# A change to a kernel

A Trainium2 kernel in raw Bass. Each change is traced through the code before it is run; then its result is given, and at the end why.

## The inputs

From the reference program:

~~~python
kernel_name = 'mk_decoder_postln_d2_seqx_r8_8e0897'
~~~

The reference program's inputs, by name, type and shape:

~~~text
x: float32 [4, 256, 256]
ctx_512: float32 [4, 512, 64]
L0_attn_Wq: float32 [256, 256]
L0_attn_Wk: float32 [256, 256]
L0_attn_Wv: float32 [256, 256]
L0_attn_Wo: float32 [256, 256]
L0_xattn_Wq: float32 [2048, 256]
L0_xattn_w_kc_q: float32 [16, 128, 192]
L0_xattn_w_kc_kv: float32 [16, 128, 64]
L0_xattn_W_qr: float32 [16, 192, 64]
L0_xattn_W_kr: float32 [16, 64, 64]
L0_xattn_Wo: float32 [256, 2048]
L0_ffn_gate_w: float32 [8, 256]
L0_ffn_w13: float32 [8, 512, 256]
L0_ffn_w2: float32 [8, 256, 256]
L0_ffn_sw1: float32 [256, 256]
L0_ffn_sw2: float32 [256, 256]
L0_ffn_sw3: float32 [256, 256]
L0_ffn_expert_bias: float32 [8]
L1_attn_w_qkv: float32 [768, 256]
L1_attn_q_norm_w: float32 [256]
L1_attn_k_norm_w: float32 [256]
L1_attn_w_o: float32 [256, 256]
L1_xattn_Wq: float32 [2048, 256]
L1_xattn_w_kc_q: float32 [16, 128, 192]
L1_xattn_w_kc_kv: float32 [16, 128, 64]
L1_xattn_W_qr: float32 [16, 192, 64]
L1_xattn_W_kr: float32 [16, 64, 64]
L1_xattn_Wo: float32 [256, 2048]
L1_ffn_gate_w: float32 [32, 256]
L1_ffn_Wg: float32 [32, 256, 96]
L1_ffn_Wu: float32 [32, 256, 96]
L1_ffn_Wd: float32 [32, 96, 256]
L1_ffn_cWg: float32 [16, 256, 128]
L1_ffn_cWu: float32 [16, 256, 128]
L1_ffn_cWd: float32 [16, 128, 256]
~~~

## The kernel

This version passes the check below. Parts that the changes do not touch are left out, as marked.

~~~python
from contextlib import ExitStack
import numpy as np
# ... lines 3 to 8 stand in the diff
ALU = mybir.AluOpType
ACT = mybir.ActivationFunctionType
AX = mybir.AxisListType
P = 128
B, S, D = 4, 256, 256
NT = B * S // P
DC = D // P
# ... lines 16 to 19 left out
UNITS = B * NPAIR * 2 * 2
E0, HID = 8, 256
BLK, QB = 32, 8
NH1, HD1, WIN = 16, 16, 128
E1, I1, C1, IC1 = 32, 96, 16, 128
HB = (E1 * I1 + C1 * IC1) // 512
LN_EPS, RMS_EPS = 1e-5, 1e-6
STAGES = 6
DEV = []
# ... lines 29 to 42 stand in the diff
        ident = at(16, P)
        identb = at(16.5, P, BF16)
        small = at(17, 7 * 256)
        KV = at(24, B * KC * 2 * DK, pattern="p (n c d) -> p n c d", c=2, d=DK)
        KVT = at(32, B * L, pattern="p (b l) -> p b l", b=B)
        QT = at(40, NPAIR * B * S, pattern="p (g s) -> p g s", g=NPAIR)
        PW = at(72, NPAIR * D, pattern="p (g n) -> p g n", g=NPAIR)
        PR = [at(80 + 2 * i, L) for i in range(4)]
        PT = [at(88 + 8 * i, 4 * 2 * S, pattern="p (k h s) -> p k h s", k=KC, h=2) for i in range(2)]
        AR = 104
        cols = [0]
        def col(n):
            cols[0] += n
            return small[:, cols[0] - n:cols[0]]
        stats, aggr = col(6), col(2 * NT).rearrange("p (t c) -> p t c", c=2)
        vareps, rstd, mhalf = col(NT), col(NT), col(1)
        nmax, esum, rinv = col(8), col(8), col(8)
        ld = {}
        def load(eng, name, dst, src):
            ld[name] = sem("ld_" + name) if name not in ld else ld[name]
            eng.dma_start(dst, src).then_inc(ld[name], 16)
        def declare(*names):
            for n in names:
                ld[n] = sem("ld_" + n)
        declare("x", "xT", "a0qk", "a0v", "a0o", "kv", "kvtab", "ident", "x0fold", "x0proj")
        s_identb = sem("identb_ready")
        s_const = sem("const_ready")
        o_ready, y_added, var_ready, rstd_ready = sem("out_ready"), sem("y_added"), sem("var_ready"), sem("rstd_ready")
        xn_ready, xTp_ready, xT_ready = sem("xn_ready"), sem("xTp_ready"), sem("xT_ready")
        dve_step, act_step, pool_step = sem("dve_step"), sem("act_step"), sem("pool_step")
# ... lines 73 to 77 left out
        a0_qk, a0_qk_ev, a0_v, a0_v_ev = sem("a0_qk"), sem("a0_qk_ev"), sem("a0_v"), sem("a0_v_ev")
        a0_s, a0_max, a0_exp, a0_nrm = sem("a0_scores"), sem("a0_max"), sem("a0_exp"), sem("a0_normed")
        a0_t, a0_t_ev, a0_av, a0_o_ev = sem("a0_probsT"), sem("a0_probsT_ev"), sem("a0_av"), sem("a0_out_ev")
        kv_rot, kvt_mm, kvt_ev = sem("kv_rotated"), sem("kvT_psum"), sem("kvT_ready")
        fold_mm, fold_ev = sem("fold_psum"), sem("fold_ready")
        x_q, x_qev, x_rope = sem("q_psum"), sem("q_ready"), sem("q_rotated")
        x_s, x_max, x_exp, x_nrm = sem("scores"), sem("neg_max"), sem("probs"), sem("probs_normed")
        x_rec, x_t, x_tev_a, x_tev_d = sem("sum_recip"), sem("probsT_psum"), sem("probsT_even"), sem("probsT_odd")
        x_pv, x_ctx = sem("context_psum"), sem("context_ready")
        s_out = sem("out_stored")
        raw_ld = [sem(f"raw_loaded{i}") for i in range(3)]
        q_a, q_c, q_d = sem("q_exponents"), sem("q_rounded"), sem("q_clipped")
        declare("sw", "sw2", "gate", "route", "a1w", "a1tab", "a1n", "x1proj", "x1fold", "x1q", "x1tab")
        f_log, f_sig, f_hot = sem("f_logits"), sem("f_scores"), sem("f_onehots")
        f_wt, f_wt_ev = sem("f_wT_psum"), sem("f_wT_ready")
        f_up, f_silu, f_sh = sem("f_shared_psum"), sem("f_shared_silu"), sem("f_shared_ready")
        f_mr, f_mr_ev, f_qt, f_qt_ev = sem("f_mask_psum"), sem("f_mask_ready"), sem("f_tokT_psum"), sem("f_tokT_ready")
        f_qm, f_h, f_hs, f_hh = sem("f_masked_ready"), sem("f_hidden_psum"), sem("f_hidden_silu"), sem("f_hidden_ready")
        f_ht, f_ht_ev, f_hm = sem("f_hidT_psum"), sem("f_hidT_ready"), sem("f_hid_masked")
        a1_qkv, a1_sq, a1_v, a1_rs = sem("a1_qkv"), sem("a1_squares"), sem("a1_values"), sem("a1_rms")
        a1_qh, a1_ra, a1_qp, a1_tp, a1_tev = sem("a1_scaled"), sem("a1_cos"), sem("a1_rotated"), sem("a1_qkT"), sem("a1_qkT_ready")
        a1_pad, a1_s, a1_mx, a1_ex = sem("a1_padding"), sem("a1_scores"), sem("a1_neg_max"), sem("a1_probs")
        a1_sm, a1_rc, a1_nm, a1_t = sem("a1_masked"), sem("a1_recip"), sem("a1_normed"), sem("a1_probsT")
        a1_te_d, a1_te_a, a1_pv = sem("a1_probsT_first"), sem("a1_probsT_second"), sem("a1_pv")
# ... lines 102 to 107 stand in the diff
        wv0 = at(AR + 4, DC * D, pattern="p (c n) -> p c n", c=DC)
        wo0 = at(AR + 6, DC * D, pattern="p (c n) -> p c n", c=DC)
        qk = at(40, NT * 512, pattern="p (t n) -> p t n", t=NT)
        vT = at(56, DC * B * S, pattern="p (c s) -> p c s", c=DC)
        oT0 = at(64, DC * B * S, pattern="p (c s) -> p c s", c=DC)
        A0 = [at(80 + 2 * i, DC * D, pattern="p (m f) -> p m f", m=DC) for i in range(2)]
        AT0 = [at(84 + 2 * i, DC * D, pattern="p (c e) -> p c e", c=DC) for i in range(2)]
        a0nm, a0sum, a0rec = (col(2 * B).rearrange("p (b m) -> p b m", m=2) for _ in range(3))
# ... lines 116 to 128 left out
        kvraw = at(AR + 88, B * KC * DK, pattern="p (n d) -> p n d", d=DK)
        kvtmp = at(AR + 92, B * KC * DK, pattern="p (n d) -> p n d", d=DK)
# ... lines 131 to 140 left out
        mrow = at(40, 2 * E0 * B * S, BF16, "p (m s) -> p m s", m=2 * E0)
        q8 = at(72, 2 * NT * D, BF16, "p (s t d) -> p s t d", s=4, t=4)
        qT8 = at(94, 2 * DC * B * S, BF16, "p (s c t) -> p s c t", s=4, c=DC)
        shT = at(86, 2 * B * S, pattern="p (m s) -> p m s", m=2)
        QM = [at(160 + 16 * i, E0 * DC * 512, BF16, "p (e c s) -> p e c s", e=E0, c=DC) for i in range(2)]
        HM = [at(kb, E0 * DC * 512, BF16, "p (e c s) -> p e c s", e=E0, c=DC) for kb in (112, 160, 176, 136)]
# ... lines 147 to 150 left out
        gate0, gate1 = col(DC * E0).rearrange("p (c e) -> p c e", c=DC), col(DC * E1).rearrange("p (c e) -> p c e", c=DC)
        iota, bias0 = col(E1), col(E0)
        blkP, blkS = ([col(16) for _ in range(2)] for _ in range(2))
        blkC, blkN = ([col(8).bitcast(BF16) for _ in range(2)] for _ in range(2))
        score0, choice0 = (col(NT * E0).rearrange("p (t e) -> p t e", e=E0) for _ in range(2))
        max0 = col(NT * 8).rearrange("p (t e) -> p t e", e=8)
        idx0 = col(NT * 8).bitcast(U32).rearrange("p (t e) -> p t e", e=8)
# ... lines 158 to 168 left out
        qT1 = at(40, 4 * B * S, pattern="p (c s) -> p c s", c=4)
        kT1 = at(56, 4 * B * S, pattern="p (c s) -> p c s", c=4)
# ... lines 171 to 180 left out
        aT1 = at(94, DC * B * S, pattern="p (c s) -> p c s", c=DC)
        ss1, sse1, rs1 = (col(2 * NT).rearrange("p (t a) -> p t a", a=2) for _ in range(3))
        mhalf2 = col(2)
        mx1, es1, rc1 = ([col(4) for _ in range(3)] for _ in range(3))
        SC1 = float(1.0 / np.sqrt(HD1))
        U1 = 12 * B
# ... lines 187 to 193 left out
        AQ = at(164, DC * H * DQ, pattern="p (c n) -> p c n", c=DC)
        qtab = at(128, 2 * 3 * S, pattern="p (v c s) -> p v c s", v=2, c=3)
        QR = [at(80 + 12 * i, 3 * 2 * 512, pattern="p (c v s) -> p c v s", c=3, v=2) for i in range(2)]
        BLOCKS = [(4 * I1, 4 * k) for k in range(E1 // 4)] + [(4 * IC1, 4 * k) for k in range(C1 // 4)]
        NB = len(BLOCKS)
# ... lines 199 to 211 stand in the diff
            load(sp, "xT", XT, a["xT"])
            load(sp, "a0qk", wqk, a["a0_wqk"])
            load(sp, "a0v", wv0, a["a0_wv"])
            load(sp, "x", X, a["x"])
            load(sp, "ident", ident, a["ident"])
# ... lines 217 to 260 left out
            if STAGES > 3:
                sp.wait_ge(a1_qkv, NT)
                load(sp, "x1tab", qtab, a["x1_tab"])
                if STAGES < 6:
                    return fin()
                for n in range(2 * NB):
                    w, k = BLOCKS[n % NB][0], n % NB
                    if n == 0:
# ... lines 269 to 275 stand in the diff
                sp.wait_ge(xn_ready, NT * (STAGES - 1) + t + 1)
                sp.dma_start(out[:, t, :], X[:, t, :]).then_inc(s_out, 16)
            sp.wait_ge(s_out, 16 * NT)
        @block.tensor
        def _(pe):
            def output_and_layernorm(n, product, ready=None):
                last = n == STAGES - 1
                def transposes(t):
                    g = NT * n + t
                    pe.wait_ge(xn_ready, g + 1)
                    if g >= 2:
                        pe.wait_ge(xT_ready, g - 1)
                    for c in range(DC):
                        mm = pe.transpose(ps[4 + t % 2][:, c * P:(c + 1) * P], X[:, t, c * P:(c + 1) * P], ident)
                    mm.then_inc(xTp_ready, 1)
                for t in range(NT):
                    g = NT * n + t
                    if g >= 2:
                        pe.wait_ge(y_added, g - 1)
                    product(t, ps[2 + t % 2][:, 0:D]).then_inc(o_ready, 1)
                    if t >= 2 and not last:
                        transposes(t - 2)
                if not last:
                    transposes(NT - 2)
                    transposes(NT - 1)
            def channel_attention():
                pe.wait_ge(ld["xT"], 16)
                pe.wait_ge(ld["a0qk"], 16)
                for t in range(NT):
                    if t >= 2:
                        pe.wait_ge(a0_qk_ev, t - 1)
                    for c in range(DC):
                        mm = pe.matmul(ps[t % 2][:, :], XT[:, c, t * P:(t + 1) * P], wqk[:, c, :],
# ... lines 309 to 311 left out
                for k in range(4):
# ... lines 313 to 315 left out
                    for c in range(DC):
                        mm = pe.matmul(ps[2 + k % 2][:, :], wv0[:, c, m * P:(m + 1) * P],
                                       XT[:, c, h * 512:(h + 1) * 512], start=c == 0, stop=c == DC - 1)
# ... lines 319 to 337 left out
                def attend(b):
# ... lines 339 to 343 left out
                    for m in range(DC):
                        for c in range(DC):
                            mm = pe.matmul(ps[b % 2][:, m * D:(m + 1) * D], AT0[b % 2][:, c, m * P:(m + 1) * P],
                                           vT[:, c, b * S:(b + 1) * S], start=c == 0, stop=c == DC - 1)
# ... lines 348 to 351 left out
                for b in range(B):
                    probs_transposed(b)
                    if b + 2 < B:
# ... lines 355 to 363 left out
            def context_transposed():
                pe.wait_ge(kv_rot, 2)
                for b in range(B):
# ... lines 367 to 372 left out
            def fold_layer0():
# ... lines 374 to 380 left out
                pe.wait_ge(kvt_ev, B)
# ... lines 382 to 415 left out
            def queries_layer0():
                for half in range(2):
                    pe.wait_ge(xT_ready, NT * 0 + 4 * half + 4)
# ... lines 419 to 428 left out
            def cross_attention(lay):
                u0, g0 = UNITS * lay, UNITS // 4 * lay
                for i in range(UNITS + 6):
                    if i < UNITS:
                        g, qt, hh = i // 4, i // 2 % 2, i % 2
                        b, p = g // NPAIR, g % NPAIR
                        if i == 0:
                            pe.wait_ge(x_qev, 16 * lay + 16)
                            pe.wait_ge(kvt_ev, B)
# ... lines 438 to 462 left out
            def cross_attention_out(lay):
                def product(t, bank):
                    pe.wait_ge(x_ctx, UNITS // 4 * lay + NPAIR * (t // 2 + 1))
# ... lines 466 to 469 left out
            def experts_layer0():
                pe.wait_ge(xT_ready, 2 * NT)
# ... lines 472 to 562 left out
            def window_attention():
# ... lines 564 to 573 left out
                for t in range(NT):
                    pe.wait_ge(xT_ready, 2 * NT + t + 1)
# ... lines 576 to 598 left out
                for n in range(U1 + 6):
                    if n < U1:
# ... lines 601 to 607 left out
                        rows = slice(32 * i, 32 * i + HD1)
                        if kind == 0:
                            for c in range(4):
                                mm = pe.matmul(ps[n % 3][:, c * P:(c + 1) * P], qT1[rows, c, b * S:b * S + P],
                                               kT1[rows, c, b * S:b * S + P], start=True, stop=True)
                        else:
                            for c in range(2):
                                cc = 2 * (kind - 1) + c
                                mm = pe.matmul(ps[n % 3][:, c * S:(c + 1) * S], qT1[rows, cc, b * S + P:(b + 1) * S],
                                               kT1[rows, cc, b * S:(b + 1) * S], start=True, stop=True)
# ... lines 618 to 654 left out
                batch_out(B - 1)
# ... lines 656 to 660 left out
            def fold_layer1():
# ... lines 662 to 667 left out
                pe.wait_ge(a1_at_ev, B)
                pe.wait_ge(a1_ao, B)
                fold_outputs(bank, kckv_1, wo_1)
                pe.wait_ge(ld["x1fold"], 32)
                for g in range(NPAIR // 2):
                    for v in range(2):
                        dst, r = bank(), slice(64 * v, 64 * v + 64)
# ... lines 675 to 688 left out
            def queries_layer1():
                def narrow(k):
                    p = k % NPAIR
                    pe.wait_ge(x_rope, 3 * k + 3)
                    if k == 0:
                        pe.wait_ge(xT_ready, 4 * NT)
# ... lines 695 to 700 left out
                    for v in range(2):
                        for hh in range(2):
                            r = slice(64 * hh, 64 * hh + 64)
                            mm = pe.matmul(dst[r, :], W2[r, v, p, 1, :], src[r, 1, v, :], start=False, stop=v == 1)
                    mm.then_inc(x_q2, 1)
                for k in range(16):
                    half, p = k // NPAIR, k % NPAIR
                    if p == 0:
                        pe.wait_ge(xT_ready, 3 * NT + 4 * half + 4)
                    if k == 0:
                        pe.wait_ge(fold_ev, FOLDS0 + FOLDS1)
                    for ch in range(3):
# ... lines 713 to 715 left out
                        for c in range(DC):
                            mm = pe.matmul(ps[q % 4][:, :], AQ[:, c, (3 * p + ch) * P:(3 * p + ch + 1) * P],
                                           XT[:, c, half * 512:(half + 1) * 512], start=c == 0, stop=c == DC - 1)
                        mm.then_inc(x_q1, 1)
# ... lines 720 to 722 left out
            def experts_layer1():
                pe.wait_ge(xT_ready, 5 * NT)
                for t in range(NT):
                    for c in range(DC):
                        mm = pe.matmul(ps[6][:, t * E1:(t + 1) * E1], XT[:, c, t * P:(t + 1) * P], gate1[:, c, :],
                                       start=c == 0, stop=c == DC - 1)
                mm.then_inc(e_log, 1)
                for w in range(UF + 2):
# ... lines 731 to 745 stand in the diff
                        wd = BLOCKS[j // 4 % NB][0]
                        pe.wait_ge(e_a, j + 1)
                        if j >= 2:
                            pe.wait_ge(e_t_ev, j - 1)
                        for c in range(wd // P):
                            mm = pe.transpose(ps[4 + j % 2][:, c * P:(c + 1) * P], ab1[j % 2][:, c * P:(c + 1) * P], ident)
                        mm.then_inc(e_t, 1)
                    j = w - 2
# ... lines 754 to 760 stand in the diff
                            pe.wait_ge(e_sig, 1)
                        if j == 4 * NB:
# ... lines 763 to 770 stand in the diff
            context_transposed()
            fold_layer0()
            output_and_layernorm(0, channel_attention_out)
            if STAGES == 1:
                return
            queries_layer0()
            cross_attention(0)
            output_and_layernorm(1, cross_attention_out(0))
# ... lines 779 to 781 left out
            output_and_layernorm(2, experts_layer0_out)
# ... lines 783 to 785 left out
            output_and_layernorm(3, window_attention_out)
# ... lines 787 to 791 left out
            output_and_layernorm(4, cross_attention_out(1))
# ... lines 793 to 796 left out
        def _(dve):
            def step(ins):
                link(dve, dve_step, "dve", ins)
            def output_and_layernorm(n):
                def normalise(t):
                    g = NT * n + t
                    dve.wait_ge(rstd_ready, g + 1)
                    dve.tensor_scalar(X[:, t, :], X[:, t, :], aggr[:, t, 0:1], rstd[:, t:t + 1],
                                      ALU.subtract, ALU.mult).then_inc(xn_ready, 1)
                for t in range(NT):
                    g = NT * n + t
                    if g == 0:
                        dve.wait_ge(ld["x"], 16)
                    dve.wait_ge(o_ready, g + 1)
                    dve.tensor_tensor(X[:, t, :], ps[2 + t % 2][:, 0:D], X[:, t, :], ALU.add).then_inc(y_added, 1)
                    dve.wait_ge(y_added, g + 1)
                    step(dve.bn_stats(stats, X[:, t, :]))
                    dve.bn_aggr(aggr[:, t, :], stats).then_inc(var_ready, 1)
                    dve.wait_ge(var_ready, g + 1)
                    if t >= 1:
                        normalise(t - 1)
                normalise(NT - 1)
            def channel_attention():
# ... lines 820 to 822 left out
                def neg_max(b):
# ... lines 824 to 826 left out
                    dve.tensor_scalar(a0nm[:, b, :], a0nm[:, b, :], SC0, None, ALU.mult).then_inc(a0_max, 1)
                neg_max(0)
                neg_max(1)
                for b in range(B):
                    dve.wait_ge(a0_exp, b + 1)
                    step(dve.reciprocal(a0rec[:, b, :], a0sum[:, b, :]))
                    for m in range(DC):
                        last = dve.tensor_scalar(A0[b % 2][:, m, :], A0[b % 2][:, m, :], a0rec[:, b, m:m + 1], None, ALU.mult)
                    last.then_inc(a0_nrm, 1)
                    if b + 2 < B:
# ... lines 837 to 839 left out
            def context_transposed():
                for b in range(B):
# ... lines 842 to 861 left out
            def cross_attention(lay):
                u0, g0 = UNITS * lay, UNITS // 4 * lay
                for i in range(UNITS + 4):
                    if lay == 0 and i % 5 == 2 and i // 5 < NW8:
                        exponents(i // 5, rawq[i // 5 % 3])
                    if lay == 0 and i % 5 == 1 and 1 <= i // 5 <= NW8:
# ... lines 868 to 886 left out
            def exponents(k, src):
# ... lines 888 to 896 left out
                dve.tensor_scalar(hi, pw, 448.0 * 2.0 ** -8, None, ALU.mult)
                dve.tensor_scalar(lo, pw, -448.0 * 2.0 ** -8, None, ALU.mult)
                step(dve.tensor_scalar(st, pw, 2.0 ** -14, None, ALU.mult))
# ... lines 900 to 907 left out
            def experts_layer0():
# ... lines 909 to 937 left out
                def piece(n):
# ... lines 939 to 979 left out
                for w in range(16):
# ... lines 981 to 984 left out
                    dve.tensor_tensor(rawq[k % 2][:, (w % 2) * D:(w % 2 + 1) * D], ps[w % 2][:, D:2 * D], sg0[w % 2][:, 0:D],
                                      ALU.mult).then_inc(f_hh, 1)
# ... lines 987 to 991 left out
                    if w == 15:
                        clipped(k, rnd_a, piece(7))
# ... lines 994 to 999 left out
            def window_attention():
# ... lines 1001 to 1004 left out
                for t in range(NT):
# ... lines 1006 to 1008 left out
                    for a2 in range(2):
                        last = dve.scalar_tensor_tensor(qh[t % 2][:, a2 * D:(a2 + 1) * D], ps[2 * (t % 2)][:, a2 * D:(a2 + 1) * D],
                                                        rs1[:, t, a2:a2 + 1], nw1[:, a2, :], ALU.mult, ALU.mult)
# ... lines 1012 to 1015 left out
                    for lo, hi in ((0, hf), (hf, 0)):
                        last = dve.tensor_tensor(rot[:, :, lo:lo + hf], src[:, :, hi:hi + hf],
                                                 rope1[:, 1, t % 2:t % 2 + 1, lo:lo + hf].to_broadcast([P, 32, hf]), ALU.mult)
# ... lines 1019 to 1022 left out
                    dve.tensor_tensor(qp[t % 2][:, :, 0:HD1], ra[t % 2].rearrange("p (h d) -> p h d", d=HD1), rot, ALU.add)\
                       .then_inc(a1_qp, 1)
                    dve.wait_ge(a1_qp, t + 1)
                for n in range(U1 + 4):
                    if n < U1:
# ... lines 1028 to 1033 left out
                        else:
                            g, w, m = 2, S, mask1[:, P:3 * P]
                        sm = sm1[n % 3].rearrange("p (g w) -> p g w", g=g)
                        dve.tensor_tensor(sm, ps[n % 3][:, :].rearrange("p (g w) -> p g w", g=g),
                                          m.unsqueeze(1).to_broadcast([P, g, w]), ALU.add).then_inc(a1_sm, 1)
                        dve.wait_ge(a1_sm, n + 1)
                        step(dve.tensor_reduce(mx1[n % 3][:, 0:g], sm, AX.X, ALU.max, negate=True))
                        dve.tensor_scalar(mx1[n % 3][:, 0:g], mx1[n % 3][:, 0:g], SC1, None, ALU.mult).then_inc(a1_mx, 1)
# ... lines 1042 to 1069 left out
            def rotated_queries():
                dve.wait_ge(ld["x1tab"], 16)
                for k in range(16):
                    if k >= 2:
                        dve.wait_ge(x_q2, k - 1)
                    for ch in range(3):
                        q = 3 * k + ch
                        dve.wait_ge(x_q1, q + 1)
                        for v in range(2):
                            last = dve.tensor_tensor(QR[k % 2][:, ch, v, :].rearrange("p (b s) -> p b s", b=2),
                                                     ps[q % 4][:, :].rearrange("p (b s) -> p b s", b=2),
                                                     qtab[:, v, ch, :].unsqueeze(1).to_broadcast([P, 2, S]), ALU.mult)
                        last.then_inc(x_rope, 1)
            def experts_layer1():
                lg = ps[6][:, 0:NT * E1].rearrange("p (t e) -> p t e", e=E1)
                dve.wait_ge(e_log, 1)
                step(dve.tensor_reduce(red1, lg, AX.X, ALU.max))
                dve.tensor_tensor(lg1, lg, red1.unsqueeze(2).to_broadcast([P, NT, E1]), ALU.subtract).then_inc(e_cent, 1)
                dve.wait_ge(e_sig, 1)
                for t in range(NT):
                    last = dve.max(max1[:, t, :], score1[:, t, :])
                step(last)
                for t in range(NT):
                    last = dve.max_index(idx1[:, t, :], max1[:, t, :], score1[:, t, :])
                step(last)
                step(dve.tensor_copy(pick1, idx1[:, :, 0:4]))
                for j in range(4):
                    dst = cw1 if j == 0 else eq1
                    step(dve.tensor_tensor(dst, iota.unsqueeze(1).to_broadcast([P, NT, E1]),
                                           pick1[:, :, j:j + 1].to_broadcast([P, NT, E1]), ALU.is_equal))
                    if j:
                        step(dve.tensor_tensor(cw1, cw1, eq1, ALU.add))
                dve.wait_ge(e_exp, 1)
                step(dve.tensor_reduce(den1, rw1, AX.X, ALU.add))
                step(dve.reciprocal(den1, den1))
                step(dve.tensor_tensor(rw1, rw1, den1.unsqueeze(2).to_broadcast([P, NT, E1]), ALU.mult))
                step(dve.tensor_tensor(cw1, cw1, rw1, ALU.mult))
                step(dve.tensor_reduce(den1, cw1, AX.X, ALU.add))
                step(dve.reciprocal(den1, den1))
                step(dve.tensor_tensor(cw1, cw1, den1.unsqueeze(2).to_broadcast([P, NT, E1]), ALU.mult))
                pairs = cw1.rearrange("p t (c g) -> p t c g", g=2)
                step(dve.tensor_tensor(cws1, pairs[:, :, :, 0], pairs[:, :, :, 1], ALU.add))
                step(dve.tensor_scalar(cws1, cws1, 0.05, None, ALU.mult))
                for w in range(UF):
                    n, t = w // 4, 4 * (w // (4 * NB)) + w % 4
                    wd, e0 = BLOCKS[n % NB]
                    cw = cw1 if n % NB < E1 // 4 else cws1
                    dve.wait_ge(e_silu, w + 1)
                    if w >= 2:
                        dve.wait_ge(e_t, w - 1)
                    for e in range(4):
                        o = slice(e * wd // 4, (e + 1) * wd // 4)
# ... lines 1122 to 1130 stand in the diff
                    dve.wait_ge(e_dn, 4 * NB * (t // 4 + 1) - (2 if t % 4 < 2 else 0))
                    dve.tensor_tensor(X[:, t, :], ps[6 + t % 4 // 2][:, (t % 2) * D:(t % 2 + 1) * D], X[:, t, :], ALU.add)\
                       .then_inc(y_added, 1)
                for t in tiles:
                    g = NT * (STAGES - 1) + t
                    dve.wait_ge(y_added, g + 1)
                    step(dve.bn_stats(stats, X[:, t, :]))
                    dve.bn_aggr(aggr[:, t, :], stats).then_inc(var_ready, 1)
                    dve.wait_ge(var_ready, g + 1)
                for t in tiles:
                    dve.wait_ge(rstd_ready, NT * (STAGES - 1) + t + 1)
                    dve.tensor_scalar(X[:, t, :], X[:, t, :], aggr[:, t, 0:1], rstd[:, t:t + 1],
                                      ALU.subtract, ALU.mult).then_inc(xn_ready, 1)
# ... lines 1144 to 1146 left out
            output_and_layernorm(0)
# ... lines 1148 to 1150 left out
            output_and_layernorm(1)
# ... lines 1152 to 1154 left out
            output_and_layernorm(2)
# ... lines 1156 to 1158 left out
            output_and_layernorm(3)
# ... lines 1160 to 1164 left out
            output_and_layernorm(4)
# ... lines 1166 to 1168 left out
        @block.scalar
        def _(act):
            def output_and_layernorm(n):
                if n == STAGES - 1:
                    return
# ... lines 1174 to 1179 stand in the diff
            def channel_attention():
                for t in range(NT):
                    act.wait_ge(a0_qk, t + 1)
                    act.activation(qk[:, t, :], ps[t % 2][:, :], ACT.Copy).then_inc(a0_qk_ev, 1)
                def exps(b):
# ... lines 1185 to 1193 left out
                for b in range(B):
                    if b + 2 < B:
                        exps(b + 2)
                    act.wait_ge(a0_av, b + 1)
                    act.activation(oT0[:, :, b * S:(b + 1) * S],
                                   ps[b % 2][:, :].rearrange("p (m s) -> p m s", m=DC), ACT.Copy).then_inc(a0_o_ev, 1)
            def queries():
                for k in range(16):
                    act.wait_ge(x_q, k + 1)
                    act.activation(QT[:, k % NPAIR, (k // NPAIR) * 512:(k // NPAIR + 1) * 512], ps[k % 4][:, :],
                                   ACT.Copy).then_inc(x_qev, 1)
            def cross_attention(lay):
                u0, g0 = UNITS * lay, UNITS // 4 * lay
                for i in range(UNITS + 6):
# ... lines 1208 to 1214 left out
                    if 0 <= j < UNITS and j % 2 == 0:
# ... lines 1216 to 1219 left out
                        act.activation(PT[g % 2][:, :, j % 2, (j // 2 % 2) * P:(j // 2 % 2 + 1) * P],
                                       ps[3 + j % 2][:, :].rearrange("p (k s) -> p k s", k=KC), ACT.Copy)\
                           .then_inc(x_tev_a, 1)
                    v = i - 5
                    if v >= 0 and v % 4 == 3 and v < UNITS:
# ... lines 1225 to 1227 left out
                        act.activation(QT[:, p, b * S:(b + 1) * S], ps[5 + g % 2][:, 0:S], ACT.Copy).then_inc(x_ctx, 1)
            def experts_layer0():
                act.wait_ge(f_log, 1)
                act.activation(score0.rearrange("p t e -> p (t e)"), ps[0][:, 0:NT * E0], ACT.Sigmoid).then_inc(f_sig, 1)
                for f in range(NW8 // 2):
                    act.wait_ge(f_wt, f + 1)
                    dst = w13T[:, :, f * 512:(f + 1) * 512] if f < 8 else w2T[:, :, (f - 8) * 512:(f - 7) * 512]
                    act.activation(dst, ps[4 + f % 2][:, :].bitcast(BF16).rearrange("p (c n) -> p c n", c=DC), ACT.Copy)\
# ... lines 1236 to 1241 left out
                for f in range(4 * E0):
                    act.wait_ge(f_mr, f + 1)
                    act.activation(mrow[:, f // 2, (f % 2) * 512:(f % 2 + 1) * 512], ps[4 + f % 2][:, :], ACT.Copy)\
                       .then_inc(f_mr_ev, 1)
                def turned(s, done, bank, ev):
                    act.wait_ge(done, s + 1)
                    act.activation(qT8[:, s, :, :], ps[bank + s % 2][:, :].bitcast(BF16).rearrange("p (c t) -> p c t", c=DC),
                                   ACT.Copy).then_inc(ev, 1)
# ... lines 1250 to 1264 left out
            def window_attention():
                for t in range(NT):
                    act.wait_ge(a1_qkv, t + 1)
                    for a2 in range(2):
                        last = act.activation(junk[:, a2 * D:(a2 + 1) * D], ps[2 * (t % 2)][:, a2 * D:(a2 + 1) * D], ACT.Square,
                                              accum_out=ss1[:, t, a2:a2 + 1])
                    last.then_inc(a1_sq, 1)
                    act.activation(V1[:, t, :], ps[2 * (t % 2) + 1][:, 0:D], ACT.Copy).then_inc(a1_v, 1)
                    act.wait_ge(a1_sq, t + 1)
                    for j in ([t - 2] if t < NT - 1 else [t - 2, t - 1, t]):
                        if j >= 0:
                            act.wait_ge(a1_tp, j + 1)
                            for a2, dst in enumerate((qT1, kT1)):
                                last = act.activation(dst[:, :, j * P:(j + 1) * P],
                                                      ps[4 + 2 * (j % 2) + a2][:, :].rearrange("p (c s) -> p c s", c=4), ACT.Copy)
                            last.then_inc(a1_tev, 1)
                def batch_outT(b):
                    act.wait_ge(a1_at, b + 1)
                    act.activation(aT1[:, :, b * S:(b + 1) * S], ps[7][:, :].rearrange("p (c s) -> p c s", c=DC), ACT.Copy)\
                       .then_inc(a1_at_ev, 1)
                for n in range(U1 + 6):
# ... lines 1286 to 1297 left out
                    if 0 <= j < U1 and j // 4 % 3 != 0:
# ... lines 1299 to 1301 left out
                        act.activation(pt1[j % 3].rearrange("p c s -> p (c s)"), ps[3 + j % 2][:, :], ACT.Copy).then_inc(a1_te_a, 1)
                    if n >= 17 and (n - 17) % 12 == 0:
# ... lines 1304 to 1307 left out
                        act.activation(ao1[b % 2], ps[5 + b % 2][:, :], ACT.Copy).then_inc(a1_ao, 1)
                    if n >= 19 and (n - 19) % 12 == 0:
                        batch_outT((n - 19) // 12)
                batch_outT(B - 1)
            def narrow_queries():
                for k in range(16):
# ... lines 1314 to 1319 stand in the diff
                act.activation(score1.rearrange("p t e -> p (t e)"), ps[6][:, 0:NT * E1], ACT.Sigmoid).then_inc(e_sig, 1)
                act.activation(rw1.rearrange("p t e -> p (t e)"), lg1.rearrange("p t e -> p (t e)"), ACT.Exp).then_inc(e_exp, 1)
                for w in range(UF + 1):
                    if w < UF:
                        wd = BLOCKS[w // 4 % NB][0]
                        act.wait_ge(e_gu, w + 1)
                        if w >= 2:
                            act.wait_ge(e_a, w - 1)
                        act.activation(sg1[w % 2][:, 0:wd], ps[w % 2][:, 0:wd], ACT.Silu).then_inc(e_silu, 1)
                    j = w - 1
                    if j >= 0:
                        wd = BLOCKS[j // 4 % NB][0]
# ... lines 1332 to 1338 stand in the diff
                return
            queries()
            cross_attention(0)
            output_and_layernorm(1)
            if STAGES == 2:
                return
            experts_layer0()
            output_and_layernorm(2)
            if STAGES == 3:
                return
            window_attention()
            output_and_layernorm(3)
# ... lines 1351 to 1356 stand in the diff
                return
            experts_layer1()
        @block.gpsimd
        def _(pool):
            def step(ins):
# ... lines 1362 to 1371 stand in the diff
                def by_batch(v, d0, d1):
                    return v.rearrange("p (b k) d -> p b k d", b=B)[:, :, :, d0:d1]
                def table(i, d0, d1):
                    return kvtab[:, i:i + 1, :, d0:d1].to_broadcast([P, B, KC, d1 - d0])
                hf = DK // 2
                pool.tensor_tensor(by_batch(KV[:, :, 0, :], 0, DK), by_batch(kvraw, 0, DK), table(0, 0, DK), ALU.mult)
                pool.tensor_tensor(by_batch(kvtmp, 0, hf), by_batch(kvraw, hf, DK), table(1, 0, hf), ALU.mult)
                step(pool.tensor_tensor(by_batch(kvtmp, hf, DK), by_batch(kvraw, 0, hf), table(1, hf, DK), ALU.mult))
                pool.tensor_tensor(KV[:, :, 1, :], KV[:, :, 0, :], kvtmp, ALU.add).then_inc(kv_rot, 1)
                pool.wait_ge(kv_rot, 1)
                pool.tensor_copy(KV[:, :, 0, :], KV[:, :, 1, :]).then_inc(kv_rot, 1)
            def cross_attention(lay):
                u0 = UNITS * lay
                for i in range(UNITS):
# ... lines 1386 to 1391 stand in the diff
                ex = expo[k % 2]
                if part in (None, 0):
                    pool.wait_ge(q_a, k + 1)
                    step(pool.tensor_scalar(ex, ex, 1.5 * 2.0 ** 20, 1.0, ALU.mult, ALU.mult))
                if part in (None, 1):
                    step(pool.tensor_tensor(rnd[0], ex, src, ALU.add))
                if part in (None, 2):
                    if k >= 2:
                        pool.wait_ge(q_d, k - 1)
                    pool.tensor_tensor(rnd[1][k % 2], rnd[0], ex, ALU.subtract).then_inc(q_c, 1)
# ... lines 1402 to 1406 left out
            def window_attention():
# ... lines 1408 to 1411 left out
                for t in range(NT):
                    pool.wait_ge(a1_sq, t + 1)
                    step(pool.tensor_scalar(sse1[:, t, :], ss1[:, t, :], 1.0 / D, RMS_EPS, ALU.mult, ALU.add))
                    pool.tensor_tensor(rs1[:, t, :], sse1[:, t, :], mhalf2, ALU.pow).then_inc(a1_rs, 1)
# ... lines 1416 to 1418 left out
                    pool.tensor_tensor(ra[t % 2].rearrange("p (h d) -> p h d", d=HD1),
                                       qh[t % 2].rearrange("p (h d) -> p h d", d=HD1),
                                       rope1[:, 0, t % 2:t % 2 + 1, :].to_broadcast([P, 32, HD1]), ALU.mult).then_inc(a1_ra, 1)
                for n in range(U1):
# ... lines 1423 to 1425 left out
                    pool.tensor_tensor(v, v, rc1[n % 3][:, 0:g].unsqueeze(2).to_broadcast([P, g, 512 // g]), ALU.mult)\
                        .then_inc(a1_nm, 1)
            pool.memset(mhalf2, -0.5)
            step(pool.memset(mhalf, -0.5))
# ... lines 1430 to 1432 left out
            output_and_layernorm(0)
# ... lines 1434 to 1436 left out
            output_and_layernorm(1)
# ... lines 1438 to 1440 left out
            output_and_layernorm(2)
            if STAGES == 3:
                return
            window_attention()
            output_and_layernorm(3)
            if STAGES == 4:
                return
            cross_attention(1)
# ... lines 1449 to 1455 stand in the diff
        w = np.asarray(w)
        return np.ascontiguousarray(w.reshape(w.shape[0] // n, n, w.shape[1]).transpose(1, 0, 2))
    def T(w):
        return np.asarray(w).T
    def rope(length, dim, pairs):
# ... lines 1461 to 1467 left out
    x = np.asarray(i["x"]).reshape(B * S, D)
# ... lines 1469 to 1474 left out
    o["kv"] = rows(np.asarray(i["ctx_512"]).reshape(B * L, DK))
# ... lines 1476 to 1490 left out
    o["iota"] = over(np.arange(E1, dtype=f))
# ... lines 1492 to 1497 left out
    s, c = rope(S, HD1, False)
    o["a1_rope"] = np.ascontiguousarray(np.stack([np.concatenate([c, c], 1), np.concatenate([-s, s], 1)])
                                        .reshape(2, 2, P, HD1).transpose(2, 0, 1, 3))
    q, k = np.arange(S)[:, None], np.arange(S)[None, :]
# ... lines 1502 to 1511 left out
    s, c = rope(S, DQ, True)
    s, hf = s.T, DQ // 2
    turned = np.concatenate([s[hf:], -s[:hf]])
    o["x1_tab"] = np.ascontiguousarray(np.stack([np.tile(c.T, (2, 1)), np.tile(turned, (2, 1))])
                                       .reshape(2, 3, P, S).transpose(2, 0, 1, 3))
    def blocks(g, u, d):
        e, _, n = np.asarray(g).shape
# ... lines 1519 to 1524 left out
def kernel(**inputs):
# ... lines 1526 to 1536 left out
    return np.ascontiguousarray(got.transpose(1, 0, 2)).reshape(B, S, D)
~~~

## The check

Each version is built for the chip and then run in the instruction-level simulator with its race detector on. The run must end, and the outputs must be finite and agree with the reference within bounds. A version can fail by a data race, a semaphore race, a deadlock, NaN or inf, wrong values, a read of memory that it has not written, or a refusal by the build. The simulator fills memory that was never written with NaN and refuses most reads of bytes that still belong to an earlier tile.

## Change 1, to the kernel above

~~~diff
--- before.py
+++ after.py
@@ -3,6 +3,7 @@
 import concourse.bass as bass
 from concourse import mybir
 F32 = mybir.dt.float32
+F32R = mybir.dt.float32r
 BF16 = mybir.dt.bfloat16
 I32 = mybir.dt.int32
 U32 = mybir.dt.uint32
@@ -29,14 +30,22 @@
 def program(nc, a, out):
     ctx = ExitStack()
     with ctx:
-        mem = ctx.enter_context(nc.sbuf_tensor("mem", [P, 204 * 256], F32))
+        taken = [0]
+        def buffer(kb, n, dt):
+            taken[0] += 1
+            with ExitStack() as place:
+                if kb:
+                    place.enter_context(nc.sbuf_tensor(f"below{taken[0]}", [P, int(kb * 256)], F32))
+                t = place.enter_context(nc.sbuf_tensor(f"buffer{taken[0]}_at_{int(kb * 1024)}", [P, n], dt))
+            return t[:, :]
         ps = [ctx.enter_context(nc.psum_tensor(f"ps{i}", [P, 512], F32)) for i in range(8)]
         def sem(name):
             return ctx.enter_context(nc.semaphore(name))
         def at(kb, n, dt=F32, pattern=None, **k):
-            words = n if dt != BF16 else n // 2
-            v = mem[:, int(kb * 256):int(kb * 256) + words]
-            v = v if dt == F32 else v.bitcast(dt)
+            v = buffer(kb, n, dt)
+            return v.rearrange(pattern, **k) if pattern else v
+        def rat(kb, n, pattern=None, **k):
+            v = buffer(kb, n, F32R)
             return v.rearrange(pattern, **k) if pattern else v
         X = at(0, NT * D, pattern="p (t d) -> p t d", t=NT)
         XT = at(8, DC * B * S, pattern="p (c s) -> p c s", c=DC)
@@ -102,6 +111,7 @@
         a1_ao, a1_at, a1_at_ev = sem("a1_out_ready"), sem("a1_outT"), sem("a1_outT_ready")
         x_q1, x_q2 = sem("q_wide_psum"), sem("q_narrow_psum")
         e_log, e_sig, e_cent, e_exp, e_cw = sem("e_logits"), sem("e_scores"), sem("e_centred"), sem("e_exps"), sem("e_weights")
+        e_xlo, e_whi, e_wlo, e_t_hi = sem("e_tokens_low"), sem("e_weights_high"), sem("e_weights_low"), sem("e_actT_high")
         ring_ld = [sem(f"ring_loaded{i}") for i in range(4)]
         e_gu, e_silu, e_a, e_t, e_t_ev, e_dn = sem("e_up"), sem("e_silu"), sem("e_act"), sem("e_actT"), sem("e_actT_ready"), sem("e_down")
         wqk = at(AR, DC * 512, pattern="p (c n) -> p c n", c=DC)
@@ -199,13 +209,16 @@
         RING = [136, 148, 188, 116]
         UF = NT * NB
         sg1, ab1 = [at(40 + 2 * i, 512) for i in range(2)], [at(44 + 2 * i, 512) for i in range(2)]
-        abT = [at(48 + 2 * i, 512) for i in range(3)]
-        score1, lg1, cw1, rw1, eq1 = (at(54 + i, NT * E1, pattern="p (t e) -> p t e", e=E1) for i in range(5))
-        cws1 = at(59, NT * C1, pattern="p (t e) -> p t e", e=C1)
-        max1 = at(60, NT * 8, pattern="p (t e) -> p t e", e=8)
-        idx1 = at(60.5, NT * 8).bitcast(U32).rearrange("p (t e) -> p t e", e=8)
-        pick1 = at(61, NT * 4, pattern="p (t k) -> p t k", k=4)
-        red1, den1 = at(61.5, NT), at(61.75, NT)
+        abTh, abTl = ([rat(48 + 2 * i + 6 * v, 512) for i in range(3)] for v in range(2))
+        XTh, XTl = (rat(24 + 8 * v, DC * B * S, "p (c s) -> p c s", c=DC) for v in range(2))
+        WH, WL = [160, 64, 88], [172, 76, 100]
+        WPIECE = 3
+        score1, lg1, cw1, rw1, eq1 = (at(128 + i, NT * E1, pattern="p (t e) -> p t e", e=E1) for i in range(5))
+        cws1 = at(133, NT * C1, pattern="p (t e) -> p t e", e=C1)
+        max1 = at(134, NT * 8, pattern="p (t e) -> p t e", e=8)
+        idx1 = at(134.5, NT * 8).bitcast(U32).rearrange("p (t e) -> p t e", e=8)
+        pick1 = at(135, NT * 4, pattern="p (t k) -> p t k", k=4)
+        red1, den1 = at(135.5, NT), at(135.75, NT)
         block = ctx.enter_context(nc.Block())
         @block.sync
         def _(sp):
@@ -269,7 +282,7 @@
                         sp.wait_ge(fold_mm, FOLDS0 + FOLDS1)
                         sp.wait_ge(o_ready, 4 * NT)
                     if n >= 4:
-                        sp.wait_ge(e_dn, 4 * (n - 3))
+                        sp.wait_ge(e_wlo, WPIECE * (n - 3))
                     src = a["f1_we"][k] if k < E1 // 4 else a["f1_wc"][k - E1 // 4]
                     sp.dma_start(at(RING[n % 4], 6 * w), src).then_inc(ring_ld[n % 4], 16)
             for t in range(NT):
@@ -731,15 +744,20 @@
                     if w < UF:
                         n, t = w // 4, 4 * (w // (4 * NB)) + w % 4
                         wd = BLOCKS[n % NB][0]
-                        slot = at(RING[n % 4], 4 * wd, pattern="p (a c n) -> p a c n", a=2, c=DC)
+                        wh, wl = (rat(v[n % 3], 4 * wd, "p (a c n) -> p a c n", a=2, c=DC) for v in (WH, WL))
+                        if w == 0:
+                            pe.wait_ge(e_xlo, NT)
                         if w % 4 == 0:
-                            pe.wait_ge(ring_ld[n % 4], 16 * (n // 4 + 1))
+                            pe.wait_ge(e_wlo, WPIECE * (n + 1))
                         if w >= 2:
                             pe.wait_ge(e_a, w - 1)
                         for a2 in range(2):
+                            dst = ps[2 * a2 + w % 2][:, 0:wd]
                             for c in range(DC):
-                                mm = pe.matmul(ps[2 * a2 + w % 2][:, 0:wd], XT[:, c, t * P:(t + 1) * P], slot[:, a2, c, :],
-                                               start=c == 0, stop=c == DC - 1)
+                                xh, xl = XTh[:, c, t * P:(t + 1) * P], XTl[:, c, t * P:(t + 1) * P]
+                                pe.matmul(dst, xh, wh[:, a2, c, :], start=c == 0, stop=False)
+                                pe.matmul(dst, xh, wl[:, a2, c, :], start=False, stop=False)
+                                mm = pe.matmul(dst, xl, wh[:, a2, c, :], start=False, stop=c == DC - 1)
                         mm.then_inc(e_gu, 1)
                     j = w - 1
                     if 0 <= j < UF:
@@ -754,7 +772,7 @@
                     if 0 <= j < UF:
                         n, half, tt = j // 4, j // (4 * NB), j % 4
                         k, wd = n % NB, BLOCKS[n % NB][0]
-                        slot = at(RING[n % 4] + 4 * wd / 256, 2 * wd, pattern="p (c o) -> p c o", o=D)
+                        wh, wl = (rat(v[n % 3] + 4 * wd / 256, 2 * wd, "p (c o) -> p c o", o=D) for v in (WH, WL))
                         pe.wait_ge(e_t_ev, j + 1)
                         if j == 0:
                             pe.wait_ge(e_cent, 1)
@@ -763,8 +781,11 @@
                             pe.wait_ge(y_added, 5 * NT + 4)
                         dst = ps[6 + tt // 2][:, (tt % 2) * D:(tt % 2 + 1) * D]
                         for c in range(wd // P):
-                            mm = pe.matmul(dst, abT[j % 3][:, c * P:(c + 1) * P], slot[:, c, :],
-                                           start=k == 0 and c == 0 and tt % 2 == 0, stop=k == NB - 1 and c == wd // P - 1,
+                            ah, al = abTh[j % 3][:, c * P:(c + 1) * P], abTl[j % 3][:, c * P:(c + 1) * P]
+                            pe.matmul(dst, ah, wh[:, c, :], start=k == 0 and c == 0 and tt % 2 == 0, stop=False,
+                                      skip_group_check=True)
+                            pe.matmul(dst, ah, wl[:, c, :], start=False, stop=False, skip_group_check=True)
+                            mm = pe.matmul(dst, al, wh[:, c, :], start=False, stop=k == NB - 1 and c == wd // P - 1,
                                            skip_group_check=True)
                         mm.then_inc(e_dn, 1)
             channel_attention()
@@ -1122,9 +1143,17 @@
                         last = dve.scalar_tensor_tensor(ab1[w % 2][:, o], ps[2 + w % 2][:, o], cw[:, t, e0 + e:e0 + e + 1],
                                                         sg1[w % 2][:, o], ALU.mult, ALU.mult)
                     last.then_inc(e_a, 1)
+                    if w >= 1:
+                        low_part(w - 1)
                     if w == 4 * NB + 1:
                         final_layernorm(range(4))
+                low_part(UF - 1)
                 final_layernorm(range(4, NT))
+            def low_part(j):
+                wd = BLOCKS[j // 4 % NB][0]
+                dve.wait_ge(e_t_hi, j + 1)
+                dve.tensor_tensor(abTl[j % 3][:, 0:wd], ps[4 + j % 2][:, 0:wd], abTh[j % 3][:, 0:wd].bitcast(F32), ALU.subtract)\
+                   .then_inc(e_t_ev, 1)
             def final_layernorm(tiles):
                 for t in tiles:
                     g = NT * (STAGES - 1) + t
@@ -1174,6 +1203,9 @@
                 for t in range(NT):
                     g = NT * n + t
                     act.wait_ge(xTp_ready, g + 1)
+                    if n == 4:
+                        act.activation(XTh[:, :, t * P:(t + 1) * P],
+                                       ps[4 + t % 2][:, 0:D].rearrange("p (c s) -> p c s", c=DC), ACT.Copy)
                     act.activation(XT[:, :, t * P:(t + 1) * P],
                                    ps[4 + t % 2][:, 0:D].rearrange("p (c s) -> p c s", c=DC), ACT.Copy)\
                        .then_inc(xT_ready, 1)
@@ -1314,6 +1346,16 @@
                     act.wait_ge(x_q2, k + 1)
                     act.activation(QT[:, k % NPAIR, (k // NPAIR) * 512:(k // NPAIR + 1) * 512], ps[4 + k % 2][:, :],
                                    ACT.Copy).then_inc(x_qev, 1)
+            def weights_high(n, part):
+                size = 6 * BLOCKS[n % NB][0] // WPIECE
+                if part == 0:
+                    act.wait_ge(ring_ld[n % 4], 16 * (n // 4 + 1))
+                    if n == 0:
+                        act.wait_ge(x_q1, 48)
+                    if n >= 3:
+                        act.wait_ge(e_dn, 4 * (n - 2))
+                act.activation(rat(WH[n % 3], 3 * size)[:, part * size:(part + 1) * size],
+                               at(RING[n % 4], 3 * size)[:, part * size:(part + 1) * size], ACT.Copy).then_inc(e_whi, 1)
             def experts_layer1():
                 act.wait_ge(e_log, 1)
                 act.wait_ge(e_cent, 1)
@@ -1332,7 +1374,9 @@
                         act.wait_ge(e_t, j + 1)
                         if j >= 3:
                             act.wait_ge(e_dn, j - 2)
-                        act.activation(abT[j % 3][:, 0:wd], ps[4 + j % 2][:, 0:wd], ACT.Copy).then_inc(e_t_ev, 1)
+                        act.activation(abTh[j % 3][:, 0:wd], ps[4 + j % 2][:, 0:wd], ACT.Copy).then_inc(e_t_hi, 1)
+                    if w % 4 < WPIECE and w // 4 + 1 < 2 * NB:
+                        weights_high(w // 4 + 1, w % 4)
             channel_attention()
             output_and_layernorm(0)
             if STAGES == 1:
@@ -1351,6 +1395,8 @@
             if STAGES == 4:
                 return
             narrow_queries()
+            for part in range(WPIECE):
+                weights_high(0, part)
             cross_attention(1)
             output_and_layernorm(4)
             if STAGES == 5:
@@ -1362,10 +1408,26 @@
                 link(pool, pool_step, "pool", ins)
             def output_and_layernorm(n):
                 for t in range(NT):
-                    g = NT * n + t
-                    pool.wait_ge(var_ready, g + 1)
-                    step(pool.tensor_scalar(vareps[:, t:t + 1], aggr[:, t, 1:2], 1.0, LN_EPS, ALU.mult, ALU.add))
-                    pool.tensor_tensor(rstd[:, t:t + 1], vareps[:, t:t + 1], mhalf, ALU.pow).then_inc(rstd_ready, 1)
+                    rstd_of(NT * n + t, t)
+                    if n == 4 and t >= 3:
+                        tokens_low(t - 3)
+                if n == 4:
+                    for t in range(NT - 3, NT):
+                        tokens_low(t)
+            def rstd_of(g, t):
+                pool.wait_ge(var_ready, g + 1)
+                step(pool.tensor_scalar(vareps[:, t:t + 1], aggr[:, t, 1:2], 1.0, LN_EPS, ALU.mult, ALU.add))
+                pool.tensor_tensor(rstd[:, t:t + 1], vareps[:, t:t + 1], mhalf, ALU.pow).then_inc(rstd_ready, 1)
+            def tokens_low(t):
+                cols = slice(t * P, (t + 1) * P)
+                pool.wait_ge(xT_ready, 4 * NT + t + 1)
+                pool.tensor_tensor(XTl[:, :, cols], XT[:, :, cols], XTh[:, :, cols].bitcast(F32), ALU.subtract).then_inc(e_xlo, 1)
+            def weights_low(n, part):
+                size = 6 * BLOCKS[n % NB][0] // WPIECE
+                o = slice(part * size, (part + 1) * size)
+                pool.wait_ge(e_whi, WPIECE * n + part + 1)
+                pool.tensor_tensor(rat(WL[n % 3], 3 * size)[:, o], at(RING[n % 4], 3 * size)[:, o],
+                                   rat(WH[n % 3], 3 * size)[:, o].bitcast(F32), ALU.subtract).then_inc(e_wlo, 1)
             def rotate_context():
                 pool.wait_ge(ld["kv"], 16)
                 pool.wait_ge(ld["kvtab"], 16)
@@ -1386,6 +1448,8 @@
                     pool.wait_ge(x_rec, u0 + i + 1)
                     pool.tensor_scalar(PR[i % 4], PR[i % 4], rinv[:, i % 8:i % 8 + 1], 1.0, ALU.mult, ALU.mult)\
                         .then_inc(x_nrm, 1)
+                    if lay == 1 and i in (16, 24, 32):
+                        weights_low(0, i // 8 - 2)
                     if lay == 0 and i % 5 in (2, 3, 4) and i // 5 < NW8:
                         rounded(i // 5, rawq[i // 5 % 3], rnd_w, i % 5 - 2)
             def rounded(k, src, rnd, part=None):
@@ -1449,7 +1513,14 @@
             output_and_layernorm(4)
             if STAGES == 5:
                 return
-            output_and_layernorm(5)
+            for n in range(1, 2 * NB):
+                for part in range(WPIECE):
+                    weights_low(n, part)
+                    if n == NB + 1 and part == 0:
+                        for t in range(4):
+                            rstd_of(5 * NT + t, t)
+            for t in range(4, NT):
+                rstd_of(5 * NT + t, t)
 def layouts(i):
     f = np.float32
     def rows(w, n=P):
~~~

### Trace

1. Hunks in order.
 - `F32R` is defined.
 - `mem` is replaced by `buffer`, which allocates a padding tensor and then a typed tensor at a given KiB offset and frees both. `at` and `rat` use it.
 - New semaphores: `e_xlo`, `e_whi`, `e_wlo`, `e_t_hi`.
 - New buffers: `abTh`/`abTl` 48..60 KiB, `XTh` 24, `XTl` 32, `WH` 160/64/88, `WL` 172/76/100. Router scratch moves to 128..136.
 - SP ring refill waits on `e_wlo`.
 - PE up and down products become three matmuls each.
 - DVE gains `low_part`, ACT gains an `XTh` copy, `weights_high` and `e_t_hi`, and Pool gains `tokens_low` and `weights_low`. Pool's last `output_and_layernorm(5)` becomes interleaved `rstd_of` calls.

2. Does `buffer` land where `at` used to? Nothing else is allocated in SBUF in the printed lines, so padding of `int(kb * 256)` fp32 words puts the tensor at byte kb*1024. Offsets such as 61.75 or `RING[n % 4] + 4 * wd / 256` (6 or 8 KiB added for wd 384 or 512) are multiples of 256 bytes. BF16 callers still pass element counts, so [P, n] BF16 has the same bytes as n//2 words. Overlaying freed allocations gives the same aliasing as one large tensor, with names made unique by `taken[0]`.

3. Sizes. w=384 gives 6*384*4 = 9216 bytes and w=512 gives 12288 bytes, 12 KiB. `WH[0]` 160..172 and `WL[0]` 172..184 do not meet the rings 136..148, 148..160, 188..200, 116..128. Pairs 64/76 and 88/100 end at 88 and 112. The scratch ends below 136: `den1` is 135.75 plus 32 bytes. `abTl` ends at 60, below `WH[1]`.

4. Is `AQ` still live when `WH[0]` is written? `AQ` is 2*24*128 words, 24 KiB, 164..188. ACT's `weights_high(0, …)` comes after `narrow_queries` and has `act.wait_ge(x_q1, 48)`; 16 trips of 3 increments give exactly 48, and each follows its last `AQ` matmul. `WL[0]` is written after `e_whi`, so it inherits this.

5. `XTh` and `XTl` lie on `KV` and `KVT` (2048 words each for KC=4, DK=64). Could cross attention still be reading them? ACT writes `XTh` after `xTp_ready` 4*NT+1, from a transpose that PE issues after all of `cross_attention(1)`. MATMULs complete in program order, as the Trainium skill's tensor-engine page states, so those reads are over. Pool writes `XTl` after `xT_ready`, later still.

6. `XTh` has no increment of its own; the following `XT` activation carries `xT_ready`. ACT is strict FIFO per the same skill page and the increment fires with the later ACTIVATE, so Pool's read after `xT_ready` 4*NT+t+1 follows both. PE waits `e_xlo` NT=8, and Pool issues exactly t=0..4 in the loop (t-3) and 5..7 after it: eight.

7. Can Pool's `tokens_low(t - 3)` block the layer norm? At t=3 it needs transpose 0, which PE issues after `product(2)`; that waits for y_added of tile 0. `rstd_of(3)` has already been given, so DVE can normalise. At t=7 transpose 4 follows `product(6)`. No cycle.

8. `WH[1]` 64..88 with `WL[1]` covers the end of `QT`, `PW` and `PR`; `WH[2]`/`WL[2]` cover `PT`. ACT first writes there in `experts_layer1`, after waiting all eight `xTp_ready` of stage 4, thus after PE's attention and output products. `qtab` at 128..134 was read by DVE's `rotated_queries`, which precedes all score writes through `x_rope` and PE.

9. First block. Pool at lay 1, i=16, 24, 32 calls parts 0, 1, 2; UNITS is 128, so all occur. ACT issues the three high parts before its attention. They need ring 0, which SP gates with `fold_mm` and `o_ready` 32, both earlier. PE's first up product waits `e_wlo` 3: satisfied.

10. Steady state. ACT's `weights_high(w // 4 + 1, w % 4)` at w=0,1,2 makes block 1; PE needs `e_wlo` 6 at w=4. At w=8 block 3 waits `e_dn` 4, that is down j=0..3, which PE issues by its w=5; ACT has by then produced `abTh` up to 7. Since slot 0 was last read by block 0, it is free. SP n=4 waits `e_wlo` 3, which covers both readers of ring 0, as each low part follows its high part. The last block is n=23, made at w=88..90, before PE's w=92.

11. Activation pair. PE transposes j after `e_a` j+1; ACT copies and increments `e_t_hi`; DVE's `low_part(j)` subtracts and increments `e_t_ev`. Does DVE in trip w lock with PE? `low_part(w-1)` needs `e_a` w, given one trip earlier. Bank 4+j%2 is read by ACT, then DVE, ordered by `e_t_hi`; PE rewrites it for j+2 only after `e_t_ev` j+1. The next `abTh` slot write waits `e_dn` j-2, so PE and DVE are finished with j-3, and `abTl` inherits that wait.

12. Half-way point, NB=12. DVE at w=49 calls `low_part(48)` then `final_layernorm(range(4))`, needing `e_dn` up to 48. Down j=47 needs `e_t_ev` 48, given at w=48. Tiles 0..3 need rstd: Pool gives it after `weights_low(13, 0)`, whose high part ACT issues at w=48 after `e_dn` 44. Neither waits on DVE's final norm. PE's j=48 waits `y_added` 44, reached inside that function. No cycle; tiles 4..7 follow n=23 in Pool and all downs.

13. Accumulation flags. Up: `start=c == 0` only on xh·wh, stop only on the last xl·wh. Down: start only at k=0, c=0, even tt; odd tt uses the other half of the bank, whose bits were cleared by that start, so its first product overwrites and the rest add. The skill's PSUM page describes exactly this shared-bank idiom.

14. Values and legality. hi*hi + hi*lo + lo*hi drops only lo*lo, and `bitcast(F32)` subtracts the rounded high part. Matmul operands are all written through F32R tensors, both matmul sides F32R. Pool operands are SBUF only; `low_part` has one PSUM input. The skill gives no rounding width for float32r, so the size of the dropped term is inferred as small.

15. Weighing: no printed line yields a cycle or an unordered access. The riskiest access is the early write of `WH[0]` over `AQ`, closed by `act.wait_ge(x_q1, 48)`. Residual risk lies in the builder's treatment of overlaid F32R tensors. The forecast is a pass.

Verdict before the run: it passes the check (chance of passing: 82 in 100).

### Result

The version read memory that it had not written, or went out of bounds.

~~~text
RuntimeError: Attempt to read data for sbuf tensor buffer540_at_139264 (id: 1084) accessed memory that's potentially conflicting with
  - buffer131_at_139264 (line 39, 
~~~

## Trying a fix

The message, cut after "line 39", refuses a read through `buffer540_at_139264` of bytes held by `buffer131_at_139264`. 139264 is 136 * 1024, `RING[0]`. If 131 is the first of SP's 24 ring buffers, PE's 4 * 96 calls end at 538, ACT's `rat(WH[n % 3], 3 * size)` is 539 and its `at(RING[n % 4], 3 * size)` is 540. So the DMA wrote one tensor and `weights_high(0, 0)` read another. The new `buffer` sets this off, since `at` no longer views one `mem`. PE and Pool repeat the slip on `WH` and `WL`, PE also with other sizes and starts. Writer and readers must share a tensor. One full-size tensor per slot supplies that; caching by offset and size would still split PE's down operand from ACT's write.

~~~diff
--- before.py
+++ after.py
@@ -214,4 +214,6 @@
         WH, WL = [160, 64, 88], [172, 76, 100]
         WPIECE = 3
+        ring_buf = [at(kb, 6 * 512) for kb in RING]
+        high_buf, low_buf = ([rat(kb, 6 * 512) for kb in v] for v in (WH, WL))
         score1, lg1, cw1, rw1, eq1 = (at(128 + i, NT * E1, pattern="p (t e) -> p t e", e=E1) for i in range(5))
         cws1 = at(133, NT * C1, pattern="p (t e) -> p t e", e=C1)
@@ -285,5 +287,5 @@
                         sp.wait_ge(e_wlo, WPIECE * (n - 3))
                     src = a["f1_we"][k] if k < E1 // 4 else a["f1_wc"][k - E1 // 4]
-                    sp.dma_start(at(RING[n % 4], 6 * w), src).then_inc(ring_ld[n % 4], 16)
+                    sp.dma_start(ring_buf[n % 4][:, 0:6 * w], src).then_inc(ring_ld[n % 4], 16)
             for t in range(NT):
                 sp.wait_ge(xn_ready, NT * (STAGES - 1) + t + 1)
@@ -745,5 +747,5 @@
                         n, t = w // 4, 4 * (w // (4 * NB)) + w % 4
                         wd = BLOCKS[n % NB][0]
-                        wh, wl = (rat(v[n % 3], 4 * wd, "p (a c n) -> p a c n", a=2, c=DC) for v in (WH, WL))
+                        wh, wl = (v[n % 3][:, 0:4 * wd].rearrange("p (a c n) -> p a c n", a=2, c=DC) for v in (high_buf, low_buf))
                         if w == 0:
                             pe.wait_ge(e_xlo, NT)
@@ -773,5 +775,5 @@
                         n, half, tt = j // 4, j // (4 * NB), j % 4
                         k, wd = n % NB, BLOCKS[n % NB][0]
-                        wh, wl = (rat(v[n % 3] + 4 * wd / 256, 2 * wd, "p (c o) -> p c o", o=D) for v in (WH, WL))
+                        wh, wl = (v[n % 3][:, 4 * wd:6 * wd].rearrange("p (c o) -> p c o", o=D) for v in (high_buf, low_buf))
                         pe.wait_ge(e_t_ev, j + 1)
                         if j == 0:
@@ -1355,6 +1357,6 @@
                     if n >= 3:
                         act.wait_ge(e_dn, 4 * (n - 2))
-                act.activation(rat(WH[n % 3], 3 * size)[:, part * size:(part + 1) * size],
-                               at(RING[n % 4], 3 * size)[:, part * size:(part + 1) * size], ACT.Copy).then_inc(e_whi, 1)
+                act.activation(high_buf[n % 3][:, part * size:(part + 1) * size],
+                               ring_buf[n % 4][:, part * size:(part + 1) * size], ACT.Copy).then_inc(e_whi, 1)
             def experts_layer1():
                 act.wait_ge(e_log, 1)
@@ -1427,6 +1429,6 @@
                 o = slice(part * size, (part + 1) * size)
                 pool.wait_ge(e_whi, WPIECE * n + part + 1)
-                pool.tensor_tensor(rat(WL[n % 3], 3 * size)[:, o], at(RING[n % 4], 3 * size)[:, o],
-                                   rat(WH[n % 3], 3 * size)[:, o].bitcast(F32), ALU.subtract).then_inc(e_wlo, 1)
+                pool.tensor_tensor(low_buf[n % 3][:, o], ring_buf[n % 4][:, o],
+                                   high_buf[n % 3][:, o].bitcast(F32), ALU.subtract).then_inc(e_wlo, 1)
             def rotate_context():
                 pool.wait_ge(ld["kv"], 16)
~~~

Every ring, high and low slot now has one tensor, used by its writer and all its readers, so these reads meet their own bytes. Each holds 3072 words, 12 KiB, the size of a 512-wide block; the highest ends at 200 KiB, and a 384-wide block reads only the 2304 words written for it. Addresses and waits are unchanged. The expert stage with its F32R products has not yet run, so a hidden race or a value error remains the risk. Chance of passing: 84 in 100.

The patched version passed the check.

The run confirms that one tensor per ring, high and low slot satisfies the check, and shows no second fault; the patched version was not run on a chip. Addresses, operand extents and waits are as before, so the program does the same and only the check is quiet. It gives up nothing of the change. The call count also assumes that left-out lines call `buffer` nowhere in that span, which is a guess. The ring, `WH` and `WL` hunks were not tested apart.

## Why change 1 failed

The check's own rule decides the case: most reads of bytes that still belong to an earlier tile are refused, and the bytes belong to the tensor that wrote them. Before the change, both sides were slices of `mem`, so any two `at` calls shared one tensor. Only the checker objects: `act.wait_ge(ring_ld[n % 4], …)` already orders the load before the read. The repair restores naming, not ordering.

The trace in hindsight. Step 2 went wrong: "Overlaying freed allocations gives the same aliasing as one large tensor". It checked addresses and took the unique names as harmless, though the check refuses most reads of bytes still belonging to an earlier tile. `taken[0] += 1` inside `buffer`, together with separate `at(RING[n % 4], …)` calls on SP, ACT and Pool, was the sign to follow.

Step 14's "all written through F32R tensors" is true of the writes by ACT and Pool, but it did not ask whether PE reads the same tensors. PE's `rat(v[n % 3], …)` made tensors that nothing wrote under that name.

Step 9 followed exactly this ring load into `weights_high`, but looked only at the waits. Step 15 came near with "overlaid F32R tensors", yet left it as residual builder risk instead of testing a reader's tensor against its writer's.

The waits traced in steps 9 to 12 hold, and the patched version keeps them unchanged.

To carry over. When slices of one tensor become allocations made by a helper, check whether each call returns a new tensor, and match each read's tensor with the one that wrote those bytes, not just the address and the waits.
